# A change to a kernel

A Trainium2 kernel in Tile. Each change is traced through the code before it is run; then its result is given, and at the end why.

## The inputs

From the reference program:

~~~python
kernel_name = 'mk_gnn_ffn_d2_gnn_r8_2027c5'
~~~

The reference program's inputs, by name, type and shape:

~~~text
x: float32 [1250, 512]
src: int32 [41250]
dst: int32 [41250]
L0_gnn_wc: float32 [512, 512]
L0_gnn_wn: float32 [512, 512]
L0_gnn_bias: float32 [512]
L0_ffn_ln_g: float32 [512]
L0_ffn_ln_b: float32 [512]
L0_ffn_Wq: float32 [512, 512]
L0_ffn_Wk: float32 [512, 512]
L0_ffn_Wv: float32 [512, 512]
L0_ffn_Wo: float32 [512, 512]
L0_ffn_qn_g: float32 [64]
L0_ffn_kn_g: float32 [64]
L0_ffn_gate_W: float32 [512, 8]
L0_ffn_gate_b: float32 [8]
L0_ffn_W1: float32 [8, 512, 256]
L0_ffn_b1: float32 [8, 256]
L0_ffn_W2: float32 [8, 256, 512]
L0_ffn_b2: float32 [8, 512]
L1_gnn_W_self: float32 [512, 512]
L1_gnn_W_neigh: float32 [512, 512]
L1_gnn_bias: float32 [512]
L1_gnn_gamma: float32 [512]
L1_gnn_beta: float32 [512]
L1_ffn_pos_w: float32 [512, 1, 3]
L1_ffn_pos_b: float32 [512]
L1_ffn_qkv_w: float32 [1536, 512]
L1_ffn_qkv_b: float32 [1536]
L1_ffn_wo_w: float32 [512, 512]
L1_ffn_wo_b: float32 [512]
~~~

## The kernel

This version passes the check below.

~~~python
from contextlib import ExitStack
import concourse.bass as bass
import concourse.tile as tile
from concourse import bass_isa, mybir
from concourse._compat import with_exitstack
from concourse.bass import ds
from concourse.masks import make_identity
F32 = mybir.dt.float32
F16 = mybir.dt.float16
U16 = mybir.dt.uint16
I32 = mybir.dt.int32
AF = mybir.ActivationFunctionType
ALU = mybir.AluOpType
AX = mybir.AxisListType
N = 1250
P = 125
T = N // P
D = 512
K = D // 128
H = 8
DH = D // H
E = 8
FF = 256
NE = 41250
NCK = NE // P
GC = 10
G = NCK // GC
TOPK = 16
CHUNKS = ((0, 4), (4, 8), (8, 10))
EPS = 1e-5
LOWEST = -3.0e38
@with_exitstack
def tile_gnn_ffn_d2(ctx: ExitStack, tc: tile.TileContext, a: dict, out: bass.AP):
    nc = tc.nc
    PSUM = bass.MemoryType.PSUM
    const = ctx.enter_context(tc.tile_pool(name="const", bufs=1))
    keep = ctx.enter_context(tc.tile_pool(name="keep", bufs=1))
    wpool = ctx.enter_context(tc.tile_pool(name="wpool", bufs=3))
    work = ctx.enter_context(tc.tile_pool(name="work", bufs=2))
    def span(t0, t1):
        return slice(t0 * P, t1 * P)
    def load_w(w, name):
        t = wpool.tile([128, K, D], F32, tag="w", name=name)
        nc.sync.dma_start(t, w.rearrange("(k p) f -> p k f", p=128))
        return t
    def load_expert(e):
        t = wpool.tile([128, 2 * K * FF], F32, tag="w", name=f"we{e}")
        w1 = t[:, : K * FF].rearrange("p (k f) -> p k f", k=K)
        w2 = t[:, K * FF :].rearrange("p (f d) -> p f d", f=FF // 128)
        nc.sync.dma_start(w1, a["W1"][e].rearrange("(k p) f -> p k f", p=128))
        nc.sync.dma_start(w2, a["W2"][e].rearrange("(f p) d -> p f d", p=128))
        return w1, w2
    def row(v, name, n=D):
        t = const.tile([P, n], F32, name=name)
        nc.scalar.dma_start(t, bass.AP(tensor=v.tensor, offset=v.offset, ap=[[0, P], [1, n]]))
        return t
    def cols(v, name):
        t = const.tile(list(v.shape), F32, name=name)
        nc.scalar.dma_start(t, v)
        return t
    X = keep.tile([P, T, D], F32, name="X")
    ATu = keep.tile([P, T, N], U16, name="ATu")
    atf_pool = tc.tile_pool(name="atf", bufs=1)
    atf = atf_pool.__enter__()
    AT = atf.tile([P, T, N], F32, name="AT")
    with (
        tc.tile_pool(name="edges", bufs=1) as ix,
        tc.tile_pool(name="onehot", bufs=4) as oh,
        tc.tile_pool(name="ps_adj", bufs=2, space=PSUM) as ps_adj,
    ):
        dst_gi = ix.tile([G, GC * P], I32, name="dst_gi")
        dst_i = ix.tile([P, NCK], I32, name="dst_i")
        src_i = ix.tile([P, NCK], I32, name="src_i")
        nc.sync.dma_start(dst_gi, a["dst_g"])
        nc.scalar.dma_start(dst_i, a["dst_c"])
        nc.scalar.dma_start(src_i, a["src_c"])
        for h in range(2):
            s = slice(h * T // 2, (h + 1) * T // 2)
            nc.sync.dma_start(X[:, s, :], a["x"].rearrange("(t p) d -> p t d", p=P)[:, s, :])
        w_c = load_w(a["wc"], "w_c")
        w_n = load_w(a["wn"], "w_n")
        w_q = load_w(a["Wq"], "w_q")
        bias0 = row(a["bias0"], "bias0")
        ln_g = cols(a["ln_g"], "ln_g")
        ln_b = cols(a["ln_b"], "ln_b")
        qn_g = cols(a["qn_g"], "qn_g")
        kn_g = cols(a["kn_g"], "kn_g")
        gate_w = cols(a["gate_W"], "gate_w")
        gate_b = row(a["gate_b"], "gate_b", E)
        b1 = cols(a["b1"], "b1")
        b2 = cols(a["b2"], "b2")
        bias1 = row(a["bias1"], "bias1")
        gamma = row(a["gamma"], "gamma")
        beta1 = row(a["beta"], "beta1")
        pos_w = cols(a["pos_w"], "pos_w")
        pos_b = cols(a["pos_b"], "pos_b")
        qk_b = cols(a["qk_b"], "qk_b")
        v_b = row(a["v_b"], "v_b")
        wo_b = row(a["wo_b"], "wo_b")
        ident = const.tile([128, 128], F32, name="ident")
        make_identity(nc, ident)
        ones = const.tile([P, 1], F32, name="ones")
        nc.vector.memset(ones, 1.0)
        causal = const.tile([P, P], F32, name="causal")
        nc.gpsimd.memset(causal, 0.0)
        nc.gpsimd.affine_select(
            out=causal, in_=causal, compare_op=ALU.is_ge, fill=LOWEST, base=0,
            pattern=[[-1, P]], channel_multiplier=1,
        )
        ids = ix.tile([P, N], F16, name="ids")
        nc.gpsimd.iota(ids, pattern=[[1, N]], base=0, channel_multiplier=0,
                       allow_small_or_imprecise_dtypes=True)
        low = ix.tile([G, T], F32, name="low")
        nc.gpsimd.iota(low, pattern=[[P, T]], base=0, channel_multiplier=0,
                       allow_small_or_imprecise_dtypes=True)
        g_end = ix.tile([G, 1], F32, name="g_end")
        nc.gpsimd.iota(g_end, pattern=[[0, 1]], base=GC, channel_multiplier=GC,
                       allow_small_or_imprecise_dtypes=True)
        dst_gf = ix.tile([G, GC * P], F32, name="dst_gf")
        nc.vector.tensor_copy(dst_gf, dst_gi)
        d_min = ix.tile([G, 1], F32, name="d_min")
        d_max = ix.tile([G, 1], F32, name="d_max")
        nc.vector.tensor_reduce(d_min, dst_gf, AX.X, ALU.min)
        nc.vector.tensor_reduce(d_max, dst_gf, AX.X, ALU.max)
        dst_f = ix.tile([P, NCK], F32, name="dst_f")
        src_f = ix.tile([P, NCK], F32, name="src_f")
        nc.vector.tensor_copy(dst_f, dst_i)
        nc.vector.tensor_copy(src_f, src_i)
        live = ix.tile([G, T], F32, name="live")
        below = ix.tile([G, T], F32, name="below")
        nc.vector.tensor_scalar(live, low, d_max, None, op0=ALU.is_le)
        nc.vector.tensor_scalar(below, low, float(P), d_min, op0=ALU.add, op1=ALU.is_gt)
        nc.vector.tensor_mul(live, live, below)
        g_rest = ix.tile([G, 1], F32, name="g_rest")
        nc.vector.tensor_scalar(g_rest, g_end, -1.0, float(NCK + GC), op0=ALU.mult, op1=ALU.add)
        marks = ix.tile([G, 2, T], F32, name="marks")
        nc.vector.tensor_scalar(marks[:, 0, :], live, g_rest, None, op0=ALU.mult)
        nc.vector.tensor_scalar(marks[:, 1, :], live, g_end, None, op0=ALU.mult)
        tops = ix.tile([G, 2, T], F32, name="tops")
        nc.gpsimd.partition_all_reduce(tops, marks, G, bass_isa.ReduceOp.max)
        first = ix.tile([1, T], F32, name="first")
        nc.vector.tensor_scalar(first, tops[0:1, 0, :], -1.0, float(NCK), op0=ALU.mult, op1=ALU.add)
        limits = ix.tile([1, 2, T], I32, name="limits")
        nc.vector.tensor_tensor(limits[:, 0, :], first, tops[0:1, 1, :], ALU.min)
        nc.vector.tensor_copy(limits[:, 1, :], tops[0:1, 1, :])
        zero = ix.tile([P, 4 * P], F16, name="zero")
        nc.vector.memset(zero, 0.0)
        for m in range(T):
            begin = nc.values_load(limits[0:1, 0, m : m + 1], min_val=0, max_val=NCK - GC)
            end = nc.values_load(limits[0:1, 1, m : m + 1], min_val=0, max_val=NCK)
            acc = [ps_adj.tile([P, 512], F32, name=f"acc{j}") for j in range(3)]
            for j, (t0, t1) in enumerate(CHUNKS):
                n = (t1 - t0) * P
                nc.tensor.matmul(acc[j][:, :n], zero[:, :P], zero[:, :n], start=True, stop=False)
            with tc.For_i(begin, end, GC) as c_any:
                c0 = nc.s_assert_within(c_any, 0, NCK - GC)
                for c in range(GC):
                    d_hot = oh.tile([P, P], F16, name="d_hot")
                    s_hot = oh.tile([P, N], F16, name="s_hot")
                    nc.vector.tensor_scalar(d_hot, ids[:, span(m, m + 1)], dst_f[:, ds(c0 + c, 1)],
                                            None, op0=ALU.is_equal)
                    nc.vector.tensor_scalar(s_hot, ids, src_f[:, ds(c0 + c, 1)],
                                            None, op0=ALU.is_equal)
                    for j, (t0, t1) in enumerate(CHUNKS):
                        nc.tensor.matmul(acc[j][:, : (t1 - t0) * P], d_hot, s_hot[:, span(t0, t1)],
                                         start=False, stop=False)
            for j, (t0, t1) in enumerate(CHUNKS):
                n = (t1 - t0) * P
                nc.tensor.matmul(acc[j][:, :n], zero[:, :P], zero[:, :n], start=False, stop=True)
                nc.scalar.copy(AT[:, m, span(t0, t1)], acc[j][:, :n])
            nc.gpsimd.tensor_copy(ATu[:, m, :], AT[:, m, :])
    psum = ctx.enter_context(tc.tile_pool(name="psum", bufs=3, space=PSUM))
    def ps_mm():
        return psum.tile([128, 512], F32, tag="mm", name="ps_mm")
    def ps_tp():
        return psum.tile([128, 512], F32, tag="tp", name="ps_tp", bufs=2)
    def ps_o():
        return psum.tile([128, 512], F32, tag="o", name="ps_o", bufs=2)
    def ps_sm():
        return psum.tile([128, 512], F32, tag="sm", name="ps_sm", bufs=1)
    def norm(dest, x):
        st = work.tile([P, 6], F32, name="st")
        mv = work.tile([P, 2], F32, name="mv")
        rs = work.tile([P, 1], F32, name="rs")
        nc.vector.bn_stats(st, x)
        nc.vector.bn_aggr(mv, st)
        nc.vector.tensor_scalar(rs, mv[:, 1:2], EPS, None, op0=ALU.add)
        nc.vector.reciprocal(rs, rs)
        nc.scalar.sqrt(rs, rs)
        nc.vector.tensor_scalar(dest, x, mv[:, 0:1], rs, op0=ALU.subtract, op1=ALU.mult)
    def transposed(x):
        ps = ps_tp()
        for k in range(K):
            nc.tensor.transpose(ps[:, k * P : (k + 1) * P], x[:, k * 128 : (k + 1) * 128], ident[:P, :P])
        return ps[:, : K * P].rearrange("p (k n) -> p k n", k=K)
    def product(ps, xT, t, w):
        for k in range(K):
            nc.tensor.matmul(ps, xT[:, k, span(t, t + 1)], w[:, k, :], start=(k == 0), stop=(k == K - 1))
    with tc.tile_pool(name="g0", bufs=1) as g0:
        hT = g0.tile([128, K, N], F32, name="hT")
        nb = g0.tile([P, T, D], F32, name="nb")
        for t in range(T):
            h = work.tile([P, D], F32, name="h")
            norm(h, X[:, t, :])
            nc.gpsimd.tensor_add(X[:, t, :], X[:, t, :], bias0)
            nc.scalar.copy(hT[:, :, span(t, t + 1)], transposed(h))
            ps = ps_mm()
            product(ps[:P], hT, t, w_n)
            nc.scalar.copy(nb[:, t, :], ps[:P])
        for t in range(T):
            cnt = ps_sm()
            for d in range(T):
                nc.tensor.matmul(cnt[:P, :1], AT[:, d, span(t, t + 1)], ones, start=(d == 0), stop=(d == T - 1))
            rc = work.tile([P, 1], F32, name="rc")
            nc.vector.reciprocal(rc, cnt[:P, :1])
            own = ps_mm()
            product(own[:P], hT, t, w_c)
            agg = ps_o()
            for d in range(T):
                nc.tensor.matmul(agg[:P], AT[:, d, span(t, t + 1)], nb[:, d, :], start=(d == 0), stop=(d == T - 1))
            u = work.tile([P, D], F32, name="u")
            nc.vector.tensor_add(u, X[:, t, :], own[:P])
            nc.vector.scalar_tensor_tensor(X[:, t, :], agg[:P], rc, u, op0=ALU.mult, op1=ALU.add)
    atf_pool.__exit__(None, None, None)
    def attention_out(o, sums, t):
        r = work.tile([P, H], F32, name="r")
        nc.vector.reciprocal(r, sums)
        o_sb = work.tile([P, H, DH], F32, tag="heads", name="o_sb")
        nc.vector.tensor_mul(o_sb, o[:P].rearrange("p (h d) -> p h d", h=H),
                             r[:, :, None].to_broadcast([P, H, DH]))
        oT = work.tile([128, K, P], F32, tag="xT4", name="oT")
        nc.scalar.copy(oT, transposed(o_sb.rearrange("p h d -> p (h d)")))
        return oT
    def weighted_values(o, h, probs, V, n_tiles, ap):
        pT = ap.tile([P, T, P], F32, name="pT")
        for t0 in range(0, n_tiles, 4):
            t1 = min(t0 + 4, n_tiles)
            ps = ps_tp()
            for t in range(t0, t1):
                nc.tensor.transpose(ps[:P, span(t - t0, t - t0 + 1)], probs[:, span(t, t + 1)], ident[:P, :P])
            nc.scalar.copy(pT[:, t0:t1, :], ps[:P, : (t1 - t0) * P].rearrange("p (t n) -> p t n", n=P))
        for t in range(n_tiles):
            nc.tensor.matmul(o[:P, h * DH : (h + 1) * DH], pT[:, t, :], V[:, t, h * DH : (h + 1) * DH],
                             start=(t == 0), stop=(t == n_tiles - 1))
    def attend(scores, values, finish):
        steps = [(i, h) for i in range(T) for h in range(H)]
        made = {steps[0]: scores(*steps[0])}
        for n, (i, h) in enumerate(steps):
            if n + 1 < len(steps):
                made[steps[n + 1]] = scores(*steps[n + 1])
            values(i, h, made.pop((i, h)))
            if h == H - 1:
                finish(i)
    w_k = load_w(a["Wk"], "w_k")
    w_v = load_w(a["Wv"], "w_v")
    y_pool = tc.tile_pool(name="y0", bufs=1)
    y0 = y_pool.__enter__()
    yT = y0.tile([128, K, N], F32, name="yT")
    with tc.tile_pool(name="qkv0", bufs=1) as qkv0:
        qT = qkv0.tile([128, K, N], F32, name="qT")
        kT = qkv0.tile([128, K, N], F32, name="kT")
        V = qkv0.tile([P, T, D], F32, name="V")
        for t in range(T):
            h = work.tile([P, D], F32, name="h")
            norm(h, X[:, t, :])
            h2 = work.tile([P, D], F32, name="u")
            norm(h2, h)
            hT = work.tile([128, K, P], F32, tag="xT4", name="hT_t")
            ps = transposed(h2)
            for k in range(K):
                nc.scalar.activation(hT[:, k, :], ps[:, k, :], AF.Identity,
                                     bias=ln_b[:, k : k + 1], scale=ln_g[:, k : k + 1])
            for w, g, dest in ((w_q, qn_g, qT), (w_k, kn_g, kT)):
                ps = ps_mm()
                product(ps[:P], hT, 0, w)
                sq = work.tile([P, D], F32, name="sq")
                nc.scalar.square(sq, ps[:P])
                ss = work.tile([P, H], F32, name="ss")
                nc.vector.tensor_reduce(ss, sq.rearrange("p (h d) -> p h d", h=H), AX.X, ALU.add)
                nc.vector.tensor_scalar(ss, ss, 1e-12, None, op0=ALU.add)
                nc.vector.reciprocal(ss, ss)
                nc.scalar.sqrt(ss, ss)
                xn = work.tile([P, H, DH], F32, tag="heads", name="xn")
                nc.vector.tensor_mul(xn, ps[:P].rearrange("p (h d) -> p h d", h=H),
                                     ss[:, :, None].to_broadcast([P, H, DH]))
                nc.vector.tensor_scalar(dest[:, :, span(t, t + 1)], transposed(xn.rearrange("p h d -> p (h d)")),
                                        g, 1.0 if dest is qT else float(DH) ** 0.5, op0=ALU.mult, op1=ALU.mult)
            ps = ps_mm()
            product(ps[:P], hT, 0, w_v)
            nc.scalar.copy(V[:, t, :], ps[:P])
        w_o = load_w(a["Wo"], "w_o")
        experts = {0: load_expert(0), 1: load_expert(1)}
        with tc.tile_pool(name="att0", bufs=2) as at0:
            row_state = {}
            def scores0(i, h):
                if h == 0:
                    sums = work.tile([P, H], F32, name="sums")
                    row_state[i] = (ps_o(), sums)
                sums = row_state[i][1]
                j, b = h // 2, h % 2 * DH
                n = (i + 1) * P
                s = at0.tile([P, N], F32, name="s")
                for t0 in range(0, i + 1, 4):
                    t1 = min(t0 + 4, i + 1)
                    ps = ps_mm()
                    nc.tensor.matmul(ps[:P, : (t1 - t0) * P], qT[b : b + DH, j, span(i, i + 1)],
                                     kT[b : b + DH, j, span(t0, t1)], start=True, stop=True)
                    if t1 == i + 1:
                        if t1 - 1 > t0:
                            nc.scalar.copy(s[:, span(t0, i)], ps[:P, : (i - t0) * P])
                        nc.vector.tensor_add(s[:, span(i, i + 1)], ps[:P, span(i - t0, i - t0 + 1)], causal)
                    else:
                        nc.scalar.copy(s[:, span(t0, t1)], ps[:P, : (t1 - t0) * P])
                nm = at0.tile([P, 1], F32, name="nm")
                nc.vector.tensor_reduce(nm, s[:, :n], AX.X, ALU.max, negate=True)
                nc.scalar.activation(s[:, :n], s[:, :n], AF.Exp, bias=nm, accum_out=sums[:, h : h + 1])
                return s
            def values0(i, h, probs):
                weighted_values(row_state[i][0], h, probs, V, i + 1, at0)
            def finish0(i):
                oT = attention_out(*row_state.pop(i), i)
                ps = ps_sm()
                for f in range(K):
                    for k in range(K):
                        nc.tensor.matmul(ps[:, f * P : (f + 1) * P], w_o[:, k, f * 128 : (f + 1) * 128],
                                         oT[:, k, :], start=(k == 0), stop=(k == K - 1))
                nc.vector.tensor_copy(yT[:, :, span(i, i + 1)], ps[:, : K * P].rearrange("p (k n) -> p k n", k=K))
            attend(scores0, values0, finish0)
    with tc.tile_pool(name="moe", bufs=2) as moe:
        gate = moe.tile([P, T, E], F32, name="gate", bufs=1)
        for t in range(T):
            ps = ps_sm()
            for k in range(K):
                nc.tensor.matmul(ps[:P, :E], yT[:, k, span(t, t + 1)], gate_w[:, k, :],
                                 start=(k == 0), stop=(k == K - 1))
            g = moe.tile([P, E], F32, name="g")
            nc.vector.tensor_add(g, ps[:P, :E], gate_b)
            nm = moe.tile([P, 1], F32, name="nm")
            nc.vector.tensor_reduce(nm, g, AX.X, ALU.max, negate=True)
            total = moe.tile([P, 1], F32, name="total")
            nc.scalar.activation(g, g, AF.Exp, bias=nm, accum_out=total)
            nc.vector.reciprocal(total, total)
            nc.vector.tensor_scalar(gate[:, t, :], g, total, None, op0=ALU.mult)
            ps = ps_tp()
            nc.tensor.transpose(ps[:E, :P], gate[:, t, :], ident[:P, :P])
            gT = moe.tile([E, P], F32, name="gT")
            nc.vector.tensor_copy(gT, ps[:E, :P])
            ps = ps_o()
            nc.tensor.matmul(ps[:P], gT, b2, start=True, stop=True)
            nc.vector.tensor_add(X[:, t, :], X[:, t, :], ps[:P])
        for e in range(E):
            if e + 2 < E:
                experts[e + 2] = load_expert(e + 2)
            elif e + 2 == E:
                w_s = load_w(a["W_self"], "w_s")
            else:
                w_m = load_w(a["W_neigh"], "w_m")
            w1, w2 = experts.pop(e)
            hid = moe.tile([128, FF // 128, N], F32, name="hid")
            for f in range(FF // 128):
                for t0, t1 in CHUNKS:
                    n = (t1 - t0) * P
                    ps = ps_mm()
                    for k in range(K):
                        nc.tensor.matmul(ps[:, :n], w1[:, k, f * 128 : (f + 1) * 128], yT[:, k, span(t0, t1)],
                                         start=(k == 0), stop=(k == K - 1))
                    c = e * (FF // 128) + f
                    nc.scalar.activation(hid[:, f, span(t0, t1)], ps[:, :n], AF.Gelu_apprx_tanh,
                                         bias=b1[:, c : c + 1])
            for t in range(T):
                ps = ps_o()
                for f in range(FF // 128):
                    nc.tensor.matmul(ps[:P], hid[:, f, span(t, t + 1)], w2[:, f, :],
                                     start=(f == 0), stop=(f == FF // 128 - 1))
                nc.vector.scalar_tensor_tensor(X[:, t, :], ps[:P], gate[:, t, e : e + 1], X[:, t, :],
                                               op0=ALU.mult, op1=ALU.add)
    y_pool.__exit__(None, None, None)
    with tc.tile_pool(name="g1", bufs=1) as g1, tc.tile_pool(name="adj", bufs=2) as adj:
        w_q = load_w(a["qkv"][:, :D], "w_q1")
        hT = g1.tile([128, K, N], F32, name="hT1")
        nb = g1.tile([P, T, D], F32, name="nb1")
        for t in range(T):
            h = work.tile([P, D], F32, name="h")
            norm(h, X[:, t, :])
            nc.scalar.copy(hT[:, :, span(t, t + 1)], transposed(h))
            ps = ps_mm()
            product(ps[:P], hT, t, w_m)
            nc.scalar.copy(nb[:, t, :], ps[:P])
        for t in range(T):
            at = adj.tile([P, N], F32, name="at")
            nc.gpsimd.tensor_copy(at, ATu[:, t, :])
            deg = work.tile([P, 1], F32, name="rc")
            nc.vector.tensor_reduce(deg, at, AX.X, ALU.add)
            nc.vector.tensor_scalar(deg, deg, 1.0, None, op0=ALU.max)
            nc.vector.reciprocal(deg, deg)
            ad = adj.tile([P, T, P], F32, name="ad")
            for t0, t1 in CHUNKS:
                ps = ps_tp()
                for s in range(t0, t1):
                    nc.tensor.transpose(ps[:P, span(s - t0, s - t0 + 1)], at[:, span(s, s + 1)], ident[:P, :P])
                nc.scalar.copy(ad[:, t0:t1, :], ps[:P, : (t1 - t0) * P].rearrange("p (t n) -> p t n", n=P))
            own = ps_mm()
            product(own[:P], hT, t, w_s)
            agg = ps_o()
            for s in range(T):
                nc.tensor.matmul(agg[:P], ad[:, s, :], nb[:, s, :], start=(s == 0), stop=(s == T - 1))
            u = work.tile([P, D], F32, name="u")
            nc.vector.tensor_add(u, own[:P], bias1)
            nc.vector.scalar_tensor_tensor(u, agg[:P], deg, u, op0=ALU.mult, op1=ALU.add)
            h = work.tile([P, D], F32, name="h")
            norm(h, u)
            nc.gpsimd.tensor_mul(h, h, gamma)
            nc.gpsimd.tensor_add(h, h, beta1)
            nc.gpsimd.tensor_add(X[:, t, :], X[:, t, :], h)
    w_k = load_w(a["qkv"][:, D : 2 * D], "w_k1")
    w_v = load_w(a["qkv"][:, 2 * D :], "w_v1")
    with tc.tile_pool(name="qkv1", bufs=1) as qkv1:
        qT = qkv1.tile([128, K, N], F32, name="qT1")
        kT = qkv1.tile([128, K, N], F32, name="kT1")
        V = qkv1.tile([P, T, D], F32, name="V1")
        with tc.tile_pool(name="conv", bufs=1) as conv:
            hT = conv.tile([128, K, N + 2], F32, name="hTp")
            xT = conv.tile([128, K, N], F32, name="xT")
            nc.vector.memset(hT[:, :, 0:1], 0.0)
            nc.vector.memset(hT[:, :, N + 1 : N + 2], 0.0)
            for t in range(T):
                h = work.tile([P, D], F32, name="h")
                norm(h, X[:, t, :])
                nc.gpsimd.tensor_add(X[:, t, :], X[:, t, :], wo_b)
                nc.scalar.copy(hT[:, :, 1 + t * P : 1 + (t + 1) * P], transposed(h))
            for k in range(K):
                c = xT[:, k, :]
                nc.vector.tensor_scalar(c, hT[:, k, 1 : N + 1], pos_w[:, k, 1:2], pos_b[:, k : k + 1],
                                        op0=ALU.mult, op1=ALU.add)
                nc.vector.scalar_tensor_tensor(c, hT[:, k, 0:N], pos_w[:, k, 0:1], c, op0=ALU.mult, op1=ALU.add)
                nc.vector.scalar_tensor_tensor(c, hT[:, k, 2 : N + 2], pos_w[:, k, 2:3], c,
                                               op0=ALU.mult, op1=ALU.add)
                nc.gpsimd.tensor_add(c, c, hT[:, k, 1 : N + 1])
            for w, dest, c0, by in ((w_q, qT, 0, float(D) ** -0.5), (w_k, kT, K, 1.0)):
                for f in range(K):
                    for t0, t1 in CHUNKS:
                        n = (t1 - t0) * P
                        ps = ps_mm()
                        for k in range(K):
                            nc.tensor.matmul(ps[:, :n], w[:, k, f * 128 : (f + 1) * 128], xT[:, k, span(t0, t1)],
                                             start=(k == 0), stop=(k == K - 1))
                        nc.vector.tensor_scalar(dest[:, f, span(t0, t1)], ps[:, :n], qk_b[:, c0 + f : c0 + f + 1],
                                                by, op0=ALU.add, op1=ALU.mult)
            w_o = load_w(a["wo"], "w_o1")
            for t in range(T):
                ps = ps_mm()
                product(ps[:P], xT, t, w_v)
                nc.vector.tensor_add(V[:, t, :], ps[:P], v_b)
        with tc.tile_pool(name="att1", bufs=2) as at1:
            row_state = {}
            def scores1(i, h):
                if h == 0:
                    sums = work.tile([P, H], F32, name="sums")
                    row_state[i] = (ps_o(), sums)
                sums = row_state[i][1]
                j, b = h // 2, h % 2 * DH
                s = at1.tile([P, N], F32, name="s1")
                for t0, t1 in CHUNKS:
                    ps = ps_mm()
                    nc.tensor.matmul(ps[:P, : (t1 - t0) * P], qT[b : b + DH, j, span(i, i + 1)],
                                     kT[b : b + DH, j, span(t0, t1)], start=True, stop=True)
                    nc.scalar.copy(s[:, span(t0, t1)], ps[:P, : (t1 - t0) * P])
                best = at1.tile([P, TOPK], F32, name="best")
                rest = at1.tile([P, N], F32, name="rest")
                nc.vector.max(out=best[:, 0:8], in_=s)
                nc.vector.match_replace(out=rest, in_to_replace=best[:, 0:8], in_values=s, imm_value=LOWEST)
                nc.vector.max(out=best[:, 8:16], in_=rest)
                nc.vector.match_replace(out=rest, in_to_replace=best[:, 8:16], in_values=rest, imm_value=LOWEST)
                nm = at1.tile([P, 1], F32, name="nm1")
                nc.vector.tensor_scalar(nm, best[:, 0:1], -1.0, None, op0=ALU.mult)
                nc.scalar.activation(s, s, AF.Exp, bias=nm)
                nc.vector.scalar_tensor_tensor(s, rest, LOWEST, s, op0=ALU.is_equal, op1=ALU.mult,
                                               accum_out=sums[:, h : h + 1])
                return s
            def values1(i, h, probs):
                weighted_values(row_state[i][0], h, probs, V, T, at1)
            def finish1(i):
                oT = attention_out(*row_state.pop(i), i)
                ps = ps_sm()
                for k in range(K):
                    nc.tensor.matmul(ps[:P], oT[:, k, :], w_o[:, k, :], start=(k == 0), stop=(k == K - 1))
                nc.vector.tensor_add(X[:, i, :], X[:, i, :], ps[:P])
                nc.sync.dma_start(out[span(i, i + 1), :], X[:, i, :])
            attend(scores1, values1, finish1)
def kernel(**inputs):
    import numpy as np
    import concourse.bacc as bacc
    from concourse.bass_utils import run_bass_kernel_spmd
    v = {k: np.asarray(x) for k, x in inputs.items()}
    def columns(x):
        return x.reshape(-1, 128).T
    src, dst = v["src"], v["dst"]
    arrays = {
        "x": v["x"],
        "src_c": src.reshape(NCK, P).T,
        "dst_c": dst.reshape(NCK, P).T,
        "dst_g": dst.reshape(G, GC * P),
        "wc": v["L0_gnn_wc"],
        "wn": v["L0_gnn_wn"],
        "bias0": v["L0_gnn_bias"],
        "ln_g": columns(v["L0_ffn_ln_g"]),
        "ln_b": columns(v["L0_ffn_ln_b"]),
        "Wq": v["L0_ffn_Wq"],
        "Wk": v["L0_ffn_Wk"],
        "Wv": v["L0_ffn_Wv"],
        "Wo": v["L0_ffn_Wo"],
        "qn_g": np.tile(v["L0_ffn_qn_g"], 2).reshape(128, 1),
        "kn_g": np.tile(v["L0_ffn_kn_g"], 2).reshape(128, 1),
        "gate_W": v["L0_ffn_gate_W"].reshape(K, 128, E).transpose(1, 0, 2),
        "gate_b": v["L0_ffn_gate_b"],
        "W1": v["L0_ffn_W1"],
        "b1": columns(v["L0_ffn_b1"]),
        "W2": v["L0_ffn_W2"],
        "b2": v["L0_ffn_b2"],
        "W_self": v["L1_gnn_W_self"].T,
        "W_neigh": v["L1_gnn_W_neigh"].T,
        "bias1": v["L1_gnn_bias"],
        "gamma": v["L1_gnn_gamma"],
        "beta": v["L1_gnn_beta"],
        "pos_w": v["L1_ffn_pos_w"].reshape(K, 128, 3).transpose(1, 0, 2),
        "pos_b": columns(v["L1_ffn_pos_b"]),
        "qkv": v["L1_ffn_qkv_w"].T,
        "qk_b": columns(v["L1_ffn_qkv_b"][: 2 * D]),
        "v_b": v["L1_ffn_qkv_b"][2 * D :],
        "wo": v["L1_ffn_wo_w"].T,
        "wo_b": v["L1_ffn_wo_b"],
    }
    nc = bacc.Bacc("TRN2", target_bir_lowering=False, num_devices=1)
    feed, args = {}, {}
    for name, x in arrays.items():
        x = np.ascontiguousarray(x)
        feed[f"in_{name}"] = x
        args[name] = nc.dram_tensor(f"in_{name}", x.shape, mybir.dt.from_np(x.dtype), kind="ExternalInput").ap()
    out = nc.dram_tensor("out", (N, D), F32, kind="ExternalOutput").ap()
    with tile.TileContext(nc) as tc:
        tile_gnn_ffn_d2(tc, args, out)
    r = run_bass_kernel_spmd(nc, [feed], core_ids=[0])
    return r.results[0]["out"]
~~~

## The check

Each version is built for the chip and then run in the instruction-level simulator with its race detector on. The run must end, and the outputs must be finite and agree with the reference within bounds. A version can fail by a data race, a semaphore race, a deadlock, NaN or inf, wrong values, a read of memory that it has not written, or a refusal by the build. The simulator fills memory that was never written with NaN and refuses most reads of bytes that still belong to an earlier tile. Tile gives a tile its slot at its first write; tiles of one tag take their slots in the order in which the code first writes them, while other ready work may be reordered; a deadlock over slots is found when the kernel is built.

## Change 1, to the kernel above

~~~diff
--- before.py
+++ after.py
@@ -59,7 +59,9 @@
         nc.scalar.dma_start(t, v)
         return t
     X = keep.tile([P, T, D], F32, name="X")
-    ATu = keep.tile([P, T, N], U16, name="ATu")
+    atu_pool = tc.tile_pool(name="atu", bufs=1)
+    atu = atu_pool.__enter__()
+    ATu = atu.tile([P, T, N], U16, name="ATu")
     atf_pool = tc.tile_pool(name="atf", bufs=1)
     atf = atf_pool.__enter__()
     AT = atf.tile([P, T, N], F32, name="AT")
@@ -169,7 +171,8 @@
                 nc.tensor.matmul(acc[j][:, :n], zero[:, :P], zero[:, :n], start=False, stop=True)
                 nc.scalar.copy(AT[:, m, span(t0, t1)], acc[j][:, :n])
             nc.gpsimd.tensor_copy(ATu[:, m, :], AT[:, m, :])
-    psum = ctx.enter_context(tc.tile_pool(name="psum", bufs=3, space=PSUM))
+    psum_pool = tc.tile_pool(name="psum", bufs=3, space=PSUM)
+    psum = psum_pool.__enter__()
     def ps_mm():
         return psum.tile([128, 512], F32, tag="mm", name="ps_mm")
     def ps_tp():
@@ -412,6 +415,7 @@
             nc.gpsimd.tensor_mul(h, h, gamma)
             nc.gpsimd.tensor_add(h, h, beta1)
             nc.gpsimd.tensor_add(X[:, t, :], X[:, t, :], h)
+    atu_pool.__exit__(None, None, None)
     w_k = load_w(a["qkv"][:, D : 2 * D], "w_k1")
     w_v = load_w(a["qkv"][:, 2 * D :], "w_v1")
     with tc.tile_pool(name="qkv1", bufs=1) as qkv1:
@@ -451,42 +455,103 @@
                 ps = ps_mm()
                 product(ps[:P], xT, t, w_v)
                 nc.vector.tensor_add(V[:, t, :], ps[:P], v_b)
-        with tc.tile_pool(name="att1", bufs=2) as at1:
-            row_state = {}
-            def scores1(i, h):
-                if h == 0:
-                    sums = work.tile([P, H], F32, name="sums")
-                    row_state[i] = (ps_o(), sums)
-                sums = row_state[i][1]
-                j, b = h // 2, h % 2 * DH
-                s = at1.tile([P, N], F32, name="s1")
-                for t0, t1 in CHUNKS:
-                    ps = ps_mm()
-                    nc.tensor.matmul(ps[:P, : (t1 - t0) * P], qT[b : b + DH, j, span(i, i + 1)],
-                                     kT[b : b + DH, j, span(t0, t1)], start=True, stop=True)
-                    nc.scalar.copy(s[:, span(t0, t1)], ps[:P, : (t1 - t0) * P])
-                best = at1.tile([P, TOPK], F32, name="best")
-                rest = at1.tile([P, N], F32, name="rest")
-                nc.vector.max(out=best[:, 0:8], in_=s)
-                nc.vector.match_replace(out=rest, in_to_replace=best[:, 0:8], in_values=s, imm_value=LOWEST)
-                nc.vector.max(out=best[:, 8:16], in_=rest)
-                nc.vector.match_replace(out=rest, in_to_replace=best[:, 8:16], in_values=rest, imm_value=LOWEST)
-                nm = at1.tile([P, 1], F32, name="nm1")
-                nc.vector.tensor_scalar(nm, best[:, 0:1], -1.0, None, op0=ALU.mult)
-                nc.scalar.activation(s, s, AF.Exp, bias=nm)
-                nc.vector.scalar_tensor_tensor(s, rest, LOWEST, s, op0=ALU.is_equal, op1=ALU.mult,
-                                               accum_out=sums[:, h : h + 1])
-                return s
-            def values1(i, h, probs):
-                weighted_values(row_state[i][0], h, probs, V, T, at1)
+        psum_pool.__exit__(None, None, None)
+        parts = ((0, 1024, 1250, 1024), (1, 226, 738, 1536), (0, 0, 512, 0),
+                 (1, 738, 1250, 2048), (0, 512, 1024, 512), (1, 0, 226, 1310))
+        with (
+            tc.tile_pool(name="att1", bufs=2) as at1,
+            tc.tile_pool(name="ps_s1", bufs=1, space=PSUM) as ps_s1,
+            tc.tile_pool(name="ps_t1", bufs=2, space=PSUM) as ps_t1,
+            tc.tile_pool(name="ps_o1", bufs=1, space=PSUM) as ps_o1,
+        ):
+            sel = at1.tile([H, D], F32, name="sel", bufs=1)
+            nc.gpsimd.memset(sel, 1.0)
+            for base, step, mult in ((0, 1, -DH), (DH - 1, -1, DH)):
+                nc.gpsimd.affine_select(out=sel, in_=sel, compare_op=ALU.is_ge, fill=0.0, base=base,
+                                        pattern=[[step, D]], channel_multiplier=mult)
+            def tp1():
+                return ps_t1.tile([128, 512], F32, tag="t", name="ps_t1")
+            def scores1(i, j):
+                S = ps_s1.tile([P, 5 * 512], F32, name="S")
+                for a_, k0, k1, c in parts:
+                    b = a_ * DH
+                    nc.tensor.matmul(S[:, c : c + k1 - k0], qT[b : b + DH, j, span(i, i + 1)],
+                                     kT[b : b + DH, j, k0:k1], start=True, stop=True)
+                if j == 0:
+                    best = at1.tile([P, H, TOPK], F32, name="best")
+                    row_state[i] = [best, None]
+                best = row_state[i][0]
+                made = []
+                for a_ in range(2):
+                    s = S[:, a_ * 1310 : a_ * 1310 + N]
+                    top = best[:, 2 * j + a_, :]
+                    rest = at1.tile([P, N], F32, tag=f"rest{a_}", name="rest")
+                    nc.vector.max(out=top[:, 0:8], in_=s)
+                    nm = at1.tile([P, 1], F32, tag=f"nm{a_}", name="nm1")
+                    nc.gpsimd.tensor_scalar(nm, top[:, 0:1], -1.0, None, op0=ALU.mult)
+                    nc.vector.match_replace(out=rest, in_to_replace=top[:, 0:8], in_values=s, imm_value=LOWEST)
+                    e = at1.tile([P, N], F32, tag=f"e{a_}", name="e")
+                    nc.scalar.activation(e, s, AF.Exp, bias=nm)
+                    made.append((top, rest, nm, e))
+                for top, rest, nm, e in made:
+                    nc.vector.max(out=top[:, 8:16], in_=rest)
+                    nc.vector.match_replace(out=rest, in_to_replace=top[:, 8:16], in_values=rest, imm_value=LOWEST)
+                    nc.scalar.activation(rest, rest, AF.Exp, bias=nm)
+                    nc.gpsimd.tensor_sub(e, e, rest)
+                return [m[3] for m in made]
+            def values1(i, j, probs):
+                if j == 0:
+                    row_state[i][1] = ps_o1.tile([128, 512], F32, name="O")
+                O = row_state[i][1]
+                pT = [at1.tile([P, T, P], F32, tag=f"pT{a_}", name="pT1") for a_ in range(2)]
+                for a_ in range(2):
+                    for t0, t1 in CHUNKS:
+                        ps = tp1()
+                        for t in range(t0, t1):
+                            nc.tensor.transpose(ps[:P, span(t - t0, t - t0 + 1)], probs[a_][:, span(t, t + 1)],
+                                                ident[:P, :P])
+                        nc.scalar.copy(pT[a_][:, t0:t1, :],
+                                       ps[:P, : (t1 - t0) * P].rearrange("p (t n) -> p t n", n=P))
+                for t in range(T):
+                    for a_ in range(2):
+                        h = 2 * j + a_
+                        nc.tensor.matmul(O[a_ * DH : (a_ + 1) * DH, j * P : (j + 1) * P],
+                                         V[:, t, h * DH : (h + 1) * DH], pT[a_][:, t, :],
+                                         start=(t == 0), stop=(t == T - 1))
             def finish1(i):
-                oT = attention_out(*row_state.pop(i), i)
-                ps = ps_sm()
+                best, O = row_state.pop(i)
+                d = at1.tile([P, H, TOPK], F32, name="d_best")
+                nc.gpsimd.tensor_sub(d, best, best[:, :, 0:1].to_broadcast([P, H, TOPK]))
+                nc.scalar.activation(d, d, AF.Exp)
+                r = at1.tile([P, H], F32, name="r1")
+                nc.vector.tensor_reduce(r, d, AX.X, ALU.add)
+                nc.vector.reciprocal(r, r)
+                ps = tp1()
+                nc.tensor.transpose(ps[:H, :P], r, ident[:P, :P])
+                rT = at1.tile([H, P], F32, name="rT")
+                nc.scalar.copy(rT, ps[:H, :P])
+                ps = tp1()
+                for k in range(K):
+                    nc.tensor.matmul(ps[:, k * P : (k + 1) * P], sel[:, k * 128 : (k + 1) * 128], rT,
+                                     start=True, stop=True)
+                R = at1.tile([128, K * P], F32, name="R", bufs=1)
+                nc.scalar.copy(R, ps[:, : K * P])
+                oT = at1.tile([128, K, P], F32, name="oT1", bufs=1)
+                nc.vector.tensor_mul(oT.rearrange("p k n -> p (k n)"), O[:, : K * P], R)
+                ps = tp1()
                 for k in range(K):
                     nc.tensor.matmul(ps[:P], oT[:, k, :], w_o[:, k, :], start=(k == 0), stop=(k == K - 1))
                 nc.vector.tensor_add(X[:, i, :], X[:, i, :], ps[:P])
                 nc.sync.dma_start(out[span(i, i + 1), :], X[:, i, :])
-            attend(scores1, values1, finish1)
+            row_state = {}
+            steps = [(i, j) for i in range(T) for j in range(H // 2)]
+            made = {steps[0]: scores1(*steps[0])}
+            for n, (i, j) in enumerate(steps):
+                if n + 1 < len(steps):
+                    made[steps[n + 1]] = scores1(*steps[n + 1])
+                values1(i, j, made.pop((i, j)))
+                if j == H // 2 - 1:
+                    finish1(i)
 def kernel(**inputs):
     import numpy as np
     import concourse.bacc as bacc
~~~

### Trace

1. The diff, hunk by hunk.
- Hunk 1: `ATu` moves from `keep` to a new pool `atu`, opened before `atf`.
- Hunk 2: `psum` is entered by hand; tags mm (3), tp (2), o (2), sm (1) unchanged.
- Hunk 3: `atu` closes after the `g1` block.
- Hunk 4: `psum` closes inside `qkv1`. New PSUM pools: `S` [125, 2560] fp32, tag t (2 bufs), `O` (1 buf). New SBUF tiles `sel`, `best`, `rest0/1`, `e0/1`, `nm0/1`, `pT0/1`, `d_best`, `r1`, `rT`, `R`, `oT1`. Scores run two heads at a time, at partitions 0 and 64.

2. Pool order and `ATu`. SBUF opens atu, atf; atf closes; y0, then g1 and adj open and close; atu closes. The last read, `tensor_copy(at, ATu[:, t, :])`, lies before the exit. At `psum_pool.__exit__` it is the only open PSUM pool, and the last `ps_mm()` is in the V loop above. `qkv1` is SBUF and still open at that exit; the builder's pool bookkeeping across memories is not printed. The new code calls only `tp1()`, never `transposed` or `ps_sm`.

3. PSUM space. `S` is 2560 × 4 = 10240 B, 5 banks; t 2 banks; `O` 1 bank. Total 16384 B, all 8 banks. It fits exactly.

4. Columns of `parts` (bank = column // 512).
- Head a=0, partitions 0..63: keys 1024:1250 → 1024:1250, bank 2; keys 0:512 → 0:512, bank 0; keys 512:1024 → 512:1024, bank 1.
- Head a=1, partitions 64..127: keys 226:738 → 1536:2048, bank 3; keys 738:1250 → 2048:2560, bank 4; keys 0:226 → 1310:1536, bank 2.
Each output stays in one bank. Head 1's view `S[:, 1310:2560]` holds keys 0..1249 in order; head 0's view is 0:1250. Columns 1250:1310 are neither written nor read. Each matmul is `start=True, stop=True`, so cleared bits harm no sum.

5. Bank 2 has two writers. Do two row tiles write it at once? The first part reads `qT[0:64]`, `kT[0:64]` and writes `S[:, 1024:1250]`; the sixth reads `qT[64:128]`, `kT[64:128]` and writes `S[:, 1310:1536]`. The Trainium skill, "TensorE: Matmul & The Clock Gate", says the row position comes from the operands' start partition and that different row groups run concurrently. These are rows 0 and 64, both with output partitions 0..124, so the same bank and all four quadrants. The Trainium skill, "PSUM — Partial Sum Buffer", says different row tiles may not access one bank at the same time, that software must synchronise them, and that such writes raise the collision error.

6. What orders them? Both write disjoint columns of one tile `S`, from one engine, and Tile gives two TensorE instructions queue order only. Row sequence of the six: 0, 64, 0, 64, 0, 64. Between parts one and six stand four matmuls of 512 columns. Part three shares row 0 with part one, and part six shares row 64 with parts two and four. Matmuls start and end in program order, so the spacing makes overlap unlikely in time, but no wait on part one's completion precedes part six. The waits for `S` being free (readers of the previous step) all attach at or before the writes and say nothing of part one's end; at step (0,0) there is no such reader. The removed block took a fresh `ps_mm()` tile per matmul, so two live tiles never shared a bank; that separation goes with it. The pair is unsynchronised from `scores1(0, 0)` onward, in all 40 steps: a PSUM bank conflict.

7. Readers of `S`. `max`, `match_replace` on VectorE and `activation(e, s, Exp)` on ScalarE read the same banks, and head 0's and head 1's views both touch bank 2. Tile serialises same-bank pairs of two engines within one tensor, which closes this. Each VectorE op has one PSUM input; `top` and `rest` are SBUF. The GpSimd ops touch `nm`, `top`, `e`, `rest`, `d`, `best`, `sel`, all SBUF.

8. Slots. `S` has one slot; its readers in step n all lie in `scores1(n)`, so the write of step n+1 waits only on earlier code. `e0/e1` (2 bufs): step n+1 is written while n is live; step n+2 is traced after `values1(n)` transposes it. `best` (2 bufs): row i+1 starts during step (i,3); `finish1(i)` frees row i before row i+2. `O` (1 buf): `values1(i+1, 0)` follows the `tensor_mul` of `finish1(i)`. Tag t: each tile is read right after its writes. No cycle forms. `row_state = {}` is bound before the first call.

9. `O` accumulation. For pair j, a=0 writes partitions 0..63 and a=1 partitions 64..127, columns j·125:(j+1)·125, ending at 500. Both operands start at partition 0, so these are column tiles in different quadrants; `start` at t=0 for a=1 clears only quadrants 2 and 3. Pair j+1's start clears bits after pair j is finished, and data stays. Partition a·64+d of block j is feature (2j+a)·64+d = 128j + partition, matching `w_o[:, k, :]`.

10. Values. `rest` has the top 16 set to LOWEST; exp(LOWEST − max) is 0, and the difference is about −3.0e38, finite. For other entries `e` and exp(`rest`) have the same input, so `e − rest` is 0. The sum `r` is Σ exp(best − best₀) over 16, at least 1. `sel`: first select keeps f − 64h ≥ 0, second 63 − f + 64h ≥ 0, so row h is 1 on head h's features. `R[m, k·125+n]` = `rT[head(128k+m), n]`, the right scale. These four matmuls all start at partition 0.

11. SBUF per partition. att1: rest, e, pT 20000 B each, `sel` 2048, `R`, `oT1` 2000 each, `best`, `d_best` 1024 each, `rT` 1000: about 69 KB. qkv1 60.5 KB, X 20.5, wpool 24.6, work about 21, const about 16. Total near 212 KB by these round figures needs a byte sum: att1 69.3k; qkv1 60480; X 20480; wpool 24576; work h, u, sq, heads 16384 + xT4 4000 + small ≈ 0.5k; const six rows 12288 + b2 2048 + ident 512 + causal 512 + small ≈ 0.6k. Sum ≈ 211.7k B against about 208 KiB. It fits by roughly 1 KB; padding is estimated, so a refusal stays possible.

12. Weighing. Values, slots and PSUM space close. SBUF is tight but under the limit by the sum. The fault present in every step is the pair of writes into bank 2 from row tiles 0 and 64 with queue order alone between them; the four intervening matmuls are the reason it might be tolerated. The forecast is a PSUM bank conflict at the first `scores1`, with refusal for space second.

Verdict before the run: it fails with a data race (chance of passing: 36 in 100).

### Result

The version failed with a data race.

~~~text
PsumBankConflict: PSUM bank conflict (core 0): PE WRITE(S_7210) and the earlier PE WRITE(S_7210) both use PSUM bank 2, partitions 0-31, and nothing orders them: the earlier instruction is PE instruction #5333 and engine PE is only synchronized with PE instructions through #5332. PSUM collision: two Tensor Engine matmuls from different row tiles (stationary operands at SBUF partitions 0 and 64, tiling mode 64x128) write the same PSUM bank quadrant (partitions 0-124 and 0-124) without ordering. The PE array runs different row tiles of one tiling mode concurrently; on trn2 this is NRT error 1004 (PSUM_COLLISION) at 4 or more fp32 columns per matmul and silently wrong sums at 1-2 columns.
Prior Instruction I-7211 :  PE Matmult wait:S[DVE_49]>=1074 out=[dt.float32@S_7210_set+1024:[[2560, 125], [1, 226]]] in=[dt.float32@kT1_6791_set+1024:[[5000, 64], [1, 226]], dt.float32@qT1_6790_set:[[5000, 64], [1, 125]]] start_tensor_calc=True stop_tensor_calc=True tile_size=(64, 128) tile_position=(0, 0) 
Current Instruction I-7216 :  PE Matmult out=[dt.float32@S_7210_set+1310:[[2560, 125], [1, 226]]] in=[dt.float32@kT1_6791_set+320000:[[5000, 64], [1, 226]], dt.float32@qT1_6790_set+320000:[[5000, 64], [1, 125]]] start_tensor_calc=True stop_tensor_calc=True tile_size=(64, 128) tile_position=(64, 0)  update:S[PE_49]+=6
~~~

## Trying a fix

Steps 5 and 6 found it: I-7211 writes `S` columns 1024:1250 from row tile 0, I-7216 writes 1310:1536 from row tile 64, and both use bank 2. A repair must give each head its own three banks; Tile places no wait between these two TensorE writes.

~~~diff
--- before.py
+++ after.py
@@ -457,10 +457,10 @@
                 nc.vector.tensor_add(V[:, t, :], ps[:P], v_b)
         psum_pool.__exit__(None, None, None)
-        parts = ((0, 1024, 1250, 1024), (1, 226, 738, 1536), (0, 0, 512, 0),
-                 (1, 738, 1250, 2048), (0, 512, 1024, 512), (1, 0, 226, 1310))
+        parts = ((0, 1024, 1250, 1024), (1, 0, 512, 1536), (0, 0, 512, 0),
+                 (1, 512, 1024, 2048), (0, 512, 1024, 512), (1, 1024, 1250, 2560))
         with (
             tc.tile_pool(name="att1", bufs=2) as at1,
             tc.tile_pool(name="ps_s1", bufs=1, space=PSUM) as ps_s1,
-            tc.tile_pool(name="ps_t1", bufs=2, space=PSUM) as ps_t1,
+            tc.tile_pool(name="ps_t1", bufs=1, space=PSUM) as ps_t1,
             tc.tile_pool(name="ps_o1", bufs=1, space=PSUM) as ps_o1,
         ):
@@ -473,5 +473,5 @@
                 return ps_t1.tile([128, 512], F32, tag="t", name="ps_t1")
             def scores1(i, j):
-                S = ps_s1.tile([P, 5 * 512], F32, name="S")
+                S = ps_s1.tile([P, 6 * 512], F32, name="S")
                 for a_, k0, k1, c in parts:
                     b = a_ * DH
@@ -484,5 +484,5 @@
                 made = []
                 for a_ in range(2):
-                    s = S[:, a_ * 1310 : a_ * 1310 + N]
+                    s = S[:, a_ * 1536 : a_ * 1536 + N]
                     top = best[:, 2 * j + a_, :]
                     rest = at1.tile([P, N], F32, tag=f"rest{a_}", name="rest")
~~~

Head 0 fills columns 0:1250 in the first three banks of `S`, head 1 fills 1536:2786 in the other three, so the row tiles share none. PSUM stays at 6 + 1 + 1 = 8 banks. With one buffer, tag t makes each tile wait for the read that follows the writes of the tile before it; no cycle appears. SBUF is unchanged and already passed the build. A fault after the first scores could still have been hidden, which is the main doubt. Chance of passing: 86 in 100.

The patched version passed the check.

The run confirms a layout in which banks 0 to 2 of `S` belong to row tile 0 and banks 3 to 5 to row tile 64; the patched version was not run on a chip. The patch cures the fault and keeps the two-head scores. It gives up the second buffer of tag t, hence overlap between its tiles. "must give each head its own three banks" is too strong: a completion wait between the two writes would also do.

## Why change 1 failed

The deciding rule is in the message and in the Trainium skill, "PSUM — Partial Sum Buffer": different row tiles may not access one bank at once, and software must order them. Before the change the kernel also alternated rows 0 and 64, but each matmul took its own `ps_mm()` tile, and two live tiles never share a bank.

On a chip an overlap means error 1004 at 226 columns, by message and page; whether these two overlap across four 512-column matmuls that complete in program order is not run.

The trace in hindsight. Steps 5 and 6 decided it and hold. The result settles the doubt of step 12: four intervening matmuls are not accepted as an order. It also settles step 11, whose sum rested on estimated padding, and step 2, which rested on unprinted pool bookkeeping: the version was built and ran. The second risk, refusal for space, does not arise in the patched version either, whose PSUM pools fill all 8 banks.

To carry over. When a change packs the outputs of several matmuls into one PSUM tile, list for each matmul its bank (column // 512 in fp32) and the start partition of its operands. Two matmuls of one tiling mode with different start partitions that write one bank and quadrant need a completion wait or an explicit drain between them, unless the layout is changed, for example to separate banks; distance in the queue does not order them.
